# A change to a kernel

A Trainium2 kernel in Tile for eight cores. Each change is traced through the code before it is run; then its result is given, and at the end why.

## The inputs

From the reference program:

~~~python
kernel_name = 'mk_early_fusion_d1_tok_img768_r4_5a510f'
~~~

The reference program's inputs, by name, type and shape, before any split over the cores:

~~~text
x: bfloat16 [32, 3, 96, 96]
txt: bfloat16 [32, 77, 192]
L0_tok_offset_w: bfloat16 [512, 3, 16, 16]
L0_tok_offset_b: bfloat16 [512]
L0_tok_dconv_w: bfloat16 [192, 3, 16, 16]
L0_tok_bn_gamma: bfloat16 [192]
L0_tok_bn_beta: bfloat16 [192]
L0_attn_W_qkv: bfloat16 [192, 576]
L0_attn_b_qkv: bfloat16 [576]
L0_ffn_slots: bfloat16 [64, 192]
L0_ffn_scale: bfloat16 [64]
L0_ffn_fc1_weight: bfloat16 [64, 192, 768]
L0_ffn_fc1_bias: bfloat16 [64, 768]
L0_ffn_fc2_weight: bfloat16 [64, 768, 192]
L0_ffn_fc2_bias: bfloat16 [64, 192]
L0_ffn_norm_weight: bfloat16 [192]
~~~

## The kernel

This version passes the check below.

~~~python
import numpy as np
import ml_dtypes
import concourse.bass as bass
from concourse import mybir
from concourse.libnrt import PhysicalAddress
from concourse.replica_groups import get_dma_mask_from_physical, logical_to_physical_core_id
BF = mybir.dt.bfloat16
F32 = mybir.dt.float32
I32 = mybir.dt.int32
ACT = mybir.ActivationFunctionType
ALU = mybir.AluOpType
AX = mybir.AxisListType
ENG = mybir.EngineType
GROUPS = [list(range(8))]
CORES = ("core_a", "core_b", "hbm")
NB = 4
R = 2
XP = 100
TXT = 77
WP = 96
IMG = 36
T = IMG + TXT
D = 192
D1 = D + 1
EPS = 1e-5
LOGEXP = "natural_log_exp_and_others"
GELU = "gelu_and_others"
def input_shard_spec():
    return {
        "x": (CORES, None, None, None),
        "txt": (CORES, None, None),
        "L0_ffn_fc1_weight": (CORES, None, None),
        "L0_ffn_fc1_bias": (CORES, None),
        "L0_ffn_fc2_weight": (CORES, None, None),
        "L0_ffn_fc2_bias": (CORES, None),
    }
C_ID, C_SEL, C_NSEL, C_MASK, C_PERM = 0, 128, 224, 320, 320 + T
C_END = C_PERM + T + 1
def _constants():
    real = np.array([(i % 6) * 6 + 2 * (i // 6 % 3) + i // 18 for i in range(IMG)] + list(range(IMG, T)))
    t, s = real[:, None], real[None, :]
    mask = np.where(s >= t, np.float32(0.99) ** np.maximum(s - t, 0).astype(np.float32), 0.0) / np.sqrt(np.float32(D))
    c = np.zeros((128, C_END), dtype=np.float32)
    c[:, :128] = np.eye(128)
    c[:T, C_MASK:C_MASK + T] = mask
    for b in range(NB):
        for ho in range(6):
            for q in range(4):
                c[b * 24 + ho * 4 + q, C_SEL + q * 24 + ho * 4 + b] = 1.0
    c[:, C_NSEL:C_NSEL + 96] = -c[:, C_SEL:C_SEL + 96]
    c[np.arange(T), C_PERM + real] = 1.0
    return c.astype(ml_dtypes.bfloat16)
def kernel(tc, ins, outs):
    nc = tc.nc
    V, S, P, G = nc.vector, nc.scalar, nc.tensor, nc.gpsimd
    out = outs[0]
    x, txt = ins["x"], ins["txt"]
    consts_d = nc.inline_tensor(_constants(), name="consts")
    with tc.tile_pool(name="sb", bufs=1) as sb, \
            tc.tile_pool(name="wk", bufs=4) as wk, \
            tc.tile_pool(name="ps", bufs=1, space=bass.MemoryType.PSUM) as ps, \
            tc.tile_pool(name="hbm", bufs=1, space=bass.MemoryType.DRAM) as hbm, \
            tc.manual_schedule(engines={ENG.Activation, ENG.DVE, ENG.PE, ENG.SP, ENG.Pool}):
        def bank(n=512, dt=F32, parts=128, name="t"):
            return ps.tile([parts, n], dt, name=name, tag="t", bufs=3)
        def one(tag, n=512, parts=128):
            return ps.tile([parts, n], F32, name=tag, tag=tag)
        st = sb.tile([WP, 3, 768], BF, name="st")
        V.memset(st[:, :, 0:192], 0.0)
        V.memset(st[:, 2:3, 576:768], 0.0)
        G.memset(st[:, 0:2, 576:768], 0.0)
        zt = sb.tile([128, 512], BF, name="zt")
        V.memset(zt[:], 0.0)
        cst = sb.tile([128, C_END], BF, name="cst")
        ow = sb.tile([128, 4, 768], BF, name="ow")
        owd = [ins["L0_tok_offset_w"][i * 256:(i + 1) * 256].rearrange("(q o) c h w -> o q (c h w)", q=2) for i in range(2)]
        nc.sync.dma_start(out=ow[:, 0:2, :], in_=owd[0])
        nc.scalar.dma_start(out=cst[:, 0:C_NSEL], in_=consts_d[:, 0:C_NSEL])
        ident = cst[:, 0:128]
        mask = cst[:T, C_MASK:C_MASK + T]
        sel = cst[:WP, C_SEL:C_SEL + 96]
        nsel = cst[:WP, C_NSEL:C_NSEL + 96]
        perm = cst[:T, C_PERM:C_PERM + T + 1]
        for b in range(NB):
            eng = (nc.sync, nc.scalar)[b % 2]
            p0 = b * 24
            xb = x[b].rearrange("c h w -> c (h w)")
            src = bass.AP(tensor=xb.tensor, offset=xb[0:1, 2 * 96:2 * 96 + 1].offset, ap=[[384, 22], [9216, 3], [1, 768]])
            eng.dma_start(out=st[p0 + 1:p0 + 23], in_=src)
        xe = x.rearrange("b c h w -> b c (h w)")
        G.dma_start(out=st[0:WP:24, :, 192:768], in_=xe[:, :, 0:576])
        G.dma_start(out=st[23:WP:24, :, 0:576], in_=xe[:, :, 90 * 96:96 * 96])
        nc.sync.dma_start(out=ow[:, 2:4, :], in_=owd[1])
        S.preload_act_table_set(LOGEXP)
        owT = sb.tile([97, 8, 512], BF, name="owT")
        nc.sync.dma_start(out=cst[:, C_NSEL:], in_=consts_d[:, C_NSEL:])
        nc.sync.dma_start(out=owT[96:97, 0, :], in_=ins["L0_tok_offset_b"].rearrange("(a n) -> a n", a=1))
        ofz = sb.tile([128, 4, 6, WP], BF, name="ofz")
        G.memset(ofz[:], 0.0)
        txs = sb.tile([TXT, NB, D], BF, name="txs")
        nc.sync.dma_start(out=txs[:], in_=txt.rearrange("b t d -> t b d"))
        dw = sb.tile([96, 2, 768], BF, name="dw")
        nc.sync.dma_start(out=dw[:], in_=ins["L0_tok_dconv_w"].rearrange("(h o) c y x -> o h (c y x)", h=2))
        wq = sb.tile([97, 2, 577], BF, name="wq")
        G.memset(wq[96:97, 1, :], 0.0)
        nc.sync.dma_start(out=wq[:96, :, 0:576], in_=ins["L0_attn_W_qkv"].rearrange("(h p) n -> p h n", h=2))
        nc.sync.dma_start(out=wq[96:97, 0, 0:576], in_=ins["L0_attn_b_qkv"].rearrange("(a n) -> a n", a=1))
        htok = sb.tile([T, NB, D1], BF, name="htok")
        gb = sb.tile([96, 2, 2], BF, name="gb")
        nc.sync.dma_start(out=gb[:, 0, :], in_=ins["L0_tok_bn_gamma"].rearrange("(h p) -> p h", h=2))
        nc.sync.dma_start(out=gb[:, 1, :], in_=ins["L0_tok_bn_beta"].rearrange("(h p) -> p h", h=2))
        nw = sb.tile([T, D], BF, name="nw")
        nc.sync.dma_start(out=nw[:], in_=ins["L0_ffn_norm_weight"].rearrange("(a n) -> a n", a=1).to_broadcast([T, D]))
        b2 = sb.tile([8, D], BF, name="b2")
        nc.sync.dma_start(out=b2[:], in_=ins["L0_ffn_fc2_bias"][:, :])
        w1 = sb.tile([97, 8, 2, 768], BF, name="w1")
        w2 = sb.tile([128, 8, 6, D], BF, name="w2")
        nc.sync.dma_start(out=w1[96:97, :, 0, :], in_=ins["L0_ffn_fc1_bias"].rearrange("(a s) n -> a s n", a=1))
        for s in range(8):
            nc.sync.dma_start(out=w1[:96, s], in_=ins["L0_ffn_fc1_weight"][s].rearrange("(h p) o -> p h o", h=2))
        for s in range(8):
            nc.sync.dma_start(out=w2[:, s], in_=ins["L0_ffn_fc2_weight"][s].rearrange("(j p) o -> p j o", j=6))
        epsv = sb.tile([128, 10], F32, name="epsv")
        eps_at = {}
        def const(val):
            if val not in eps_at:
                eps_at[val] = len(eps_at)
                V.memset(epsv[:, eps_at[val]:eps_at[val] + 1], val)
            return eps_at[val]
        SQ = float(np.sqrt(192.0))
        for val in (0.0, -1.0, EPS, EPS * EPS / (1 + EPS), D * EPS, float(np.log(SQ)), -float(np.log(SQ)), 1e-30):
            const(val)
        def rsqrt(dst, src, eps, np_, gain=1.0):
            i, g = const(eps), const(0.0 if gain == 1.0 else float(np.log(gain)))
            S.activation(dst, src, ACT.Ln, bias=epsv[:np_, i:i + 1])
            S.activation(dst, dst, ACT.Exp, scale=-0.5, bias=epsv[:np_, g:g + 1])
        def keep_warm(n, cols=512, tag="sacc0"):
            w = one(tag) if tag else bank()
            for _ in range(n):
                P.matmul(w[:, 0:cols], zt[:, 0:128], zt[:, 0:cols], start=True, stop=True, skip_group_check=True)
        ones = sb.tile([T, 128], BF, name="ones")
        V.memset(ones[:], 1.0)
        onef = sb.tile([128, 1], F32, name="onef")
        V.memset(onef[:], 1.0)
        XD = sb.tile([WP, 8, 3, XP], BF, name="XD")
        YD = sb.tile([WP, 7, 3, XP], BF, name="YD")
        XY = sb.tile([WP, 7, 3, XP], BF, name="XY")
        for t_ in (XD, YD):
            f = t_[:].rearrange("p r c w -> p (r c) w")
            V.memset(f[:, :, 0:R], 0.0)
            V.memset(f[:, :, R + 95:XP], 0.0)
        xT = sb.tile([97, 6, 2, 4, 24], BF, name="xT")
        G.memset(xT[96:97, :, 0, 0, :], 1.0)
        slots = sb.tile([64, D], BF, name="slots")
        G.dma_start(out=slots[:], in_=ins["L0_ffn_slots"][:, :])
        sscale = sb.tile([64, 1], BF, name="sscale")
        G.dma_start(out=sscale[:], in_=ins["L0_ffn_scale"].rearrange("(s a) -> s a", a=1))
        dwr = sb.tile([96, 2, 832], BF, name="dwr")
        V.memset(dwr[:, :, 0:64], 0.0)
        xh = sb.tile([97, 2, NB, T], BF, name="xh")
        V.memset(xh[96:97, 0], 1.0)
        yr = sb.tile([97, 8, 2, 8, NB], BF, name="yr")
        V.memset(yr[96:97, :, 0], 1.0)
        wT = sb.tile([128, 16, D], BF, name="wT")
        V.memset(wT[:, 8:16], 0.0)
        qT = sb.tile([96, 2, NB, T], BF, name="qT")
        kT = sb.tile([96, 2, NB, T], BF, name="kT")
        s1 = sb.tile([TXT, 2, NB], F32, name="s1")
        g1 = sb.tile([TXT, NB], F32, name="g1")
        junk = sb.tile([T, D], BF, name="junk")
        xt1 = sb.tile([TXT, NB, D], BF, name="xt1")
        ssq = sb.tile([64, 1], F32, name="ssq")
        sj = sb.tile([64, D], BF, name="sj")
        sl = sb.tile([64, D], BF, name="sl")
        slT = sb.tile([96, 2, 64], BF, name="slT")
        nm = sb.tile([TXT, NB], F32, name="nm")
        wm = sb.tile([97, 2], F32, name="wm")
        b2T = sb.tile([128, 2, 8], BF, name="b2T")
        nws = sb.tile([T, D], BF, name="nws")
        def conv_weights():
            for h in range(2):
                G.tensor_copy(dwr[:, h, 64:].rearrange("o (y c x) -> o y c x", c=3, y=16),
                              dw[:, h].rearrange("o (c y x) -> o y c x", c=3, y=16))
            starts = [64 + q * 192 for q in range(4)] + [128 + q * 192 for q in range(4)] + [j * 192 for j in range(5)]
            pts = []
            for k0, k1 in ((0, 5), (5, 8), (8, 13)):
                pts.append(bank(1024, BF))
                for k in range(k0, k1):
                    n = min(128, 832 - starts[k])
                    for h in range(2):
                        o0 = (k - k0) * 192 + h * 96
                        P.transpose(pts[-1][:n, o0:o0 + 96], dwr[:, h, starts[k]:starts[k] + n], ident[:96, :96])
            return pts
        def conv_weights_out(pts):
            wTf = wT[:].rearrange("p k o -> p (k o)")
            S.copy(wTf[:, 0:960], pts[0][:, 0:960])
            S.copy(wTf[:, 960:1536], pts[1][:, 0:576])
            S.copy(wTf[0:64, 1536:2304], pts[2][0:64, 192:960])
            S.copy(wTf[64:128, 2304:3072], pts[2][64:128, 0:768])
        def text_sum(b):
            S.activation(junk[:TXT], txs[:, b], ACT.Copy, accum_out=s1[:, 0, b:b + 1])
        def text_centre():
            S.mul(nm[:], s1[:, 0], -1.0 / D)
            for b in range(NB):
                S.activation(txc[:, b, 0:D], txs[:, b], ACT.Identity, bias=nm[:, b:b + 1])
            for b in range(NB):
                S.activation(junk[:TXT], txc[:, b, 0:D], ACT.Square, accum_out=s1[:, 1, b:b + 1])
            S.mul(txc[:, :, D], nm[:], -1.0)
            nc.sync.dma_start(out=htok[IMG:T], in_=txc[:])
        def text_rstd():
            rsqrt(g1[:], s1[:, 1], D * EPS, TXT, SQ)
        def text_norm():
            for b in range(NB):
                S.mul(xt1[:, b], txc[:, b, 0:D], g1[:, b:b + 1])
            S.activation(sl[:], slots[:], ACT.Copy, scale=ssq[:])
            S.mul(nws[:], nw[:], float((1.0 + EPS) ** -0.5))
        def centre_v():
            wv = wq[:, :, 384:576]
            V.tensor_reduce(wm[:], wv, axis=AX.X, op=ALU.add)
            V.tensor_scalar(wm[:], wm[:], 1.0 / D, None, op0=ALU.mult)
            V.tensor_sub(wv, wv, wm[:].unsqueeze(2).to_broadcast([97, 2, D]))
            V.tensor_copy(wq[:, :, 576], wm[:])
        def text_transpose():
            pt = bank(1024, BF)
            for h in range(2):
                for b in range(NB):
                    o0 = (h * NB + b) * 78
                    P.transpose(pt[:96, o0:o0 + TXT], xt1[:, b, h * 96:(h + 1) * 96], ident[:TXT, :TXT])
            pu = bank(1024, BF)
            for h in range(2):
                P.transpose(pu[:96, h * 64:h * 64 + 64], sl[:, h * 96:(h + 1) * 96], ident[:64, :64])
            P.transpose(pu[:, 128:136], b2[:, 0:128], ident[:8, :8])
            P.transpose(pu[:, 136:144], b2[:, 64:192], ident[:8, :8])
            return pt, pu
        def text_out(pt, pu):
            S.copy(xh[:96, :, :, IMG:T], pt[:96, 0:8 * 78].rearrange("p (h b t) -> p h b t", h=2, b=NB)[:, :, :, 0:TXT])
            S.copy(slT[:].rearrange("p h s -> p (h s)"), pu[:96, 0:128])
            S.copy(b2T[:].rearrange("p i s -> p (i s)"), pu[:, 128:144])
        def text_qk(which):
            dst = (qT, kT)[which]
            pqs = []
            for h in range(2):
                pqs.append(one(("off0", "sacc2")[h], NB * TXT, 96) if which else bank(NB * TXT, parts=96))
                for c in range(2):
                    kk = 97 - c
                    o0 = which * D + h * 96
                    P.matmul(pqs[h][:], wq[:kk, c, o0:o0 + 96], xh[:kk, c, :, IMG:T], start=c == 0, stop=c == 1)
            def out_copy(copy):
                for h in range(2):
                    copy(dst[:, h, :, IMG:T], pqs[h][:].rearrange("p (b t) -> p b t", b=NB))
            return out_copy
        keep_warm(5, tag=None)
        owr = sb.tile([128, 4, 768], BF, name="owr", tag="owr")
        owp = {}
        def transpose_weights(o):
            V.tensor_copy(owr[:, o].rearrange("o (y c x) -> o y c x", c=3, y=16),
                          ow[:, o].rearrange("o (c y x) -> o y c x", c=3, y=16))
            owp[o] = bank(1024, BF) if o > 1 else ps.tile([128, 1024], BF, name="owp%d" % o, tag="off%d" % o)
            for k in range(8):
                P.transpose(owp[o][:96, k * 128:(k + 1) * 128], owr[:, o, k * 96:(k + 1) * 96], ident)
        def offset_weights(o):
            (V.tensor_copy if o % 2 else S.copy)(owT[:96, :, o * 128:(o + 1) * 128],
                                                 owp[o][:96, :].rearrange("p (k o) -> p k o", k=8))
        for o in range(2):
            transpose_weights(o)
        def spread(t4):
            return t4[:].rearrange("p w h (y c x) -> p (h y) c w x", y=2, c=3)
        def win(t, r0, c0):
            return t[:, r0:r0 + 4, :, c0:c0 + 96].rearrange("p y c (w x) -> p y c w x", w=6)
        xacc = [one("sacc%d" % i) for i in range(3)]
        def patches_out(pr):
            flat = pr[:].rearrange("p w h n -> p (w h n)")
            for i in range(12):
                n = min(128, 1152 - i * 96)
                o0 = (i % 4) * 96
                P.matmul(xacc[i // 4][:n, o0:o0 + 96], flat[:, i * 96:i * 96 + n], sel, start=True, stop=True,
                         skip_group_check=True)
        sacc = []
        def accumulate(pr, first, last, m, blocks=range(9)):
            flat = pr[:].rearrange("p w h n -> p (w h n)")
            for i in blocks:
                o0 = (i % 5) * 96
                P.matmul(sacc[i // 5][:, o0:o0 + 96], flat[:, i * 128:(i + 1) * 128], m,
                         start=first and i % 5 == 0, stop=last, skip_group_check=True)
        pr0 = sb.tile([WP, 6, 2, 96], BF, name="pr0")
        str_ = st[:].rearrange("p c (r w x) -> p r c w x", r=8, w=6)
        stv = st[:].rearrange("p c (r w) -> p c r w", r=8)
        offset_weights(0)
        G.tensor_sub(YD[:, :, :, R:R + 96].rearrange("p r c w -> p c r w"), stv[:, :, 1:8], stv[:, :, 0:7])
        for k in range(4):
            V.tensor_copy(spread(pr0)[:, k], str_[:, R + k])
        offset_weights(1)
        patches_out(pr0)
        keep_warm(2, tag=None)
        for i in (1, 0, 2):
            (V.tensor_copy if i == 1 else S.copy)(
                xT[:96, 2 * i:2 * i + 2].rearrange("p a b c d -> p (a b c d)"), xacc[i][:96, 0:384])
        offp = []
        d = sb.tile([WP, 2, 384], BF, name="d")
        def offsets_out(qo, first=True, last=True):
            for wo in range(6):
                i = (qo * 6 + wo) * WP
                n = min(128, 24 * WP - i)
                P.matmul(offp[wo // 4][:n, (wo % 4) * 128:(wo % 4 + 1) * 128],
                         ofz[:].rearrange("p a w n -> p (a w n)")[:, i:i + n], ident,
                         start=first and qo == 0 and wo % 4 == 0, stop=last and qo == 3, skip_group_check=True)
        def offsets_in(qo):
            pt = bank(144)
            k = 0
            for q in range(4):
                for kh in range(2):
                    kk = 97 if k == 0 else 96
                    P.matmul(pt[:], owT[:kk, k, qo * 128:(qo + 1) * 128], xT[:kk, :, kh, q, :],
                             start=k == 0, stop=k == 7)
                    k += 1
            return (ofz[:, qo].rearrange("p w (b h q) -> p w h b q", b=4, h=6)[:, :, :, :, qo],
                    pt[:].rearrange("p (w h b) -> p w h b", w=6, h=6))
        taken = offsets_in(0)
        S.copy(*taken)
        transpose_weights(2)
        transpose_weights(3)
        V.tensor_sub(XD[:, :, :, R:R + 95].rearrange("p r c w -> p c r w"), stv[:, :, :, 1:96], stv[:, :, :, 0:95])
        V.tensor_copy(XD[:, :, :, R - 1:R].rearrange("p r c w -> p c r w"), stv[:, :, :, 0:1])
        V.tensor_scalar(XD[:, :, :, R + 95:R + 96].rearrange("p r c w -> p c r w"), stv[:, :, :, 95:96], -1.0, None, op0=ALU.mult)
        offset_weights(2)
        offset_weights(3)
        V.tensor_sub(XY[:, :, :, 0:XP - 1], XD[:, 1:8, :, 0:XP - 1], XD[:, 0:7, :, 0:XP - 1])
        centre_v()
        offp += [one("off0"), one("off1")]
        for qo in range(4):
            if qo < 3:
                taken = offsets_in(qo + 1)
            offsets_out(qo)
            if qo < 3:
                S.copy(*taken)
        sacc += [one("sacc0"), one("sacc1")]
        accumulate(pr0, True, False, sel)
        cw = conv_weights()
        keep_warm(2, tag="sacc2")
        text_sum(0)
        dv = d[:].rearrange("p y (k w j) -> p y k w j", k=4, w=6)
        for yx in range(2):
            S.copy(dv[:, yx, :, 0:4], offp[0][:WP, 0:512].rearrange("p (w k j y) -> p y k w j", w=4, k=4, j=16)[:, yx])
            V.tensor_copy(dv[:, yx, :, 4:6], offp[1][:WP, 0:256].rearrange("p (w k j y) -> p y k w j", w=2, k=4, j=16)[:, yx])
        rp = sb.tile([WP, 4, 2, 384], BF, name="rp")
        V.tensor_scalar(rp[:, 0], d[:], 0.0, 1.0, op0=ALU.max, op1=ALU.min)
        V.tensor_scalar(rp[:, 1], d[:], 0.0, -1.0, op0=ALU.min, op1=ALU.max)
        m1 = const(-1.0)
        S.activation(rp[:, 2], d[:], ACT.Relu, bias=epsv[:WP, m1:m1 + 1])
        S.activation(rp[:, 3], d[:], ACT.Relu, scale=-1.0, bias=epsv[:WP, m1:m1 + 1])
        far = sb.tile([WP, 2], F32, name="far")
        both = sb.tile([WP, 2, 384], BF, name="both")
        bjunk = sb.tile([WP, 2, 384], BF, name="bjunk")
        bprod = sb.tile([WP, 384], BF, name="bprod")
        def far_flags():
            S.activation(both[:], d[:], ACT.Abs)
            S.activation(both[:], both[:], ACT.Relu, bias=epsv[:WP, m1:m1 + 1])
            S.activation(bjunk[:], both[:], ACT.Relu, bias=epsv[:WP, m1:m1 + 1], accum_out=far[:, 1:2])
        def far_both():
            V.tensor_mul(bprod[:], both[:, 0], both[:, 1])
            S.activation(bjunk[:, 0], bprod[:], ACT.Copy, accum_out=far[:, 0:1])
        fs = sb.tile([1, 2], F32, name="fs")
        fi = sb.tile([1, 1], I32, name="fi")
        def far_sum():
            farp.append(bank(2, parts=1))
            P.matmul(farp[0][:], onef[:WP], far[:], start=True, stop=True)
        def far_level():
            V.tensor_scalar(fs[:], farp[0][:], 0.0, None, op0=ALU.is_gt)
            V.scalar_tensor_tensor(fi[:], fs[:, 1:2], 2.0, fs[:, 0:1], op0=ALU.mult, op1=ALU.add)
        farp, levels = [], []
        def load_level():
            levels.append(nc.values_load(fi[0:1, 0:1], min_val=0, max_val=3))
        txc = sb.tile([TXT, NB, D1], BF, name="txc", tag="owr")
        def text_rest():
            for b in (1, 2, 3):
                text_sum(b)
            S.activation(sj[:], slots[:], ACT.Square, accum_out=ssq[:])
            text_centre()
        def slots_floor():
            V.tensor_scalar(ssq[:], ssq[:], 1e-10, None, op0=ALU.max)
            rsqrt(ssq[:], ssq[:], 0.0, 64)
        def slots_scale():
            V.tensor_mul(ssq[:], ssq[:], sscale[:])
        gaps = {0: far_flags, 1: text_rest, 3: far_both, 5: lambda: (slots_floor(), conv_weights_out(cw), text_rstd()),
                9: far_sum, 10: slots_scale, 11: far_level, 12: load_level, 13: text_norm}
        shift = [0, -1, 1, -2]
        wgt = sb.tile([WP, 4, 4, 384], BF, name="wgt")
        def cross(i, j):
            return win(XY, R + shift[i], R + shift[j]), wgt[:, i, j, :], (i == 3) != (j == 3)
        def weights(i, j0, j1):
            V.tensor_mul(wgt[:, i, j0:j1], rp[:, j0:j1, 1, :], rp[:, i, 0, :].unsqueeze(1).to_broadcast([WP, j1 - j0, 384]))
        def spread_weights(w):
            return w.rearrange("p (k w x) -> p k w x", k=4, w=6).unsqueeze(2).to_broadcast([WP, 4, 3, 6, 16])
        def product(eng, term, name, half=None):
            img, w, neg = term
            pr = wk.tile([WP, 6, 2, 96], BF, name=name, bufs=2 if eng is G else 4)
            wb = spread_weights(w)
            if half is None:
                eng.tensor_mul(spread(pr), img, wb)
            else:
                eng.tensor_mul(spread(pr)[:, 0:3], img[:, 0:3], wb[:, 0:3])
                half.tensor_mul(spread(pr)[:, 3:4], img[:, 3:4], wb[:, 3:4])
            return pr, nsel if neg else sel
        xs_ = [(win(XD, R, R + shift[j]), rp[:, j, 1, :], j == 3) for j in range(4)]
        ys_ = [(win(YD, R + shift[j], R), rp[:, j, 0, :], j == 3) for j in range(4)]
        on_pool = [(None, ys_[1]), (None, ys_[2]), (None, ys_[3]), (1, cross(1, 2)), (1, cross(1, 3)), (2, cross(2, 1))]
        have = {None}
        on_vec = [xs_[0], xs_[1], ys_[0], (0, 0, 4), cross(0, 0), cross(0, 1), (1, 0, 4), xs_[2], xs_[3], cross(0, 2), cross(0, 3),
                  (2, 0, 2), cross(1, 0), cross(1, 1), (3, 0, 2), cross(2, 0), cross(3, 0), cross(3, 1)]
        tv, tp, n = 0.0, 0.0, 0
        pooled = []
        def feed_pool(count):
            nonlocal tp
            for _ in range(count):
                tp += 2.45
                pooled.append((tp, product(G, on_pool.pop(0)[1], "prp")))
        def drain_pool(now):
            while pooled and pooled[0][0] <= now:
                pr, m = pooled.pop(0)[1]
                accumulate(pr, False, False, m)
        feed_pool(2)
        for item in on_vec:
            if len(item) == 3 and isinstance(item[0], int):
                weights(*item)
                have.add(item[0])
                tv += 0.9
                continue
            tv += 0.68
            pr, m = product(V, item, "pr")
            drain_pool(tv)
            accumulate(pr, False, False, m)
            if on_pool and len(pooled) < 2 and on_pool[0][0] in have:
                feed_pool(1)
            keep_warm(1, 192, tag="sacc2")
            if n in gaps:
                gaps[n]()
            n += 1
        assert not on_pool
        drain_pool(1e9)
        def far_samples():
            fb = sb.tile([WP, 6144], F32, name="fb", tag="og")
            d32, cur, hat = (fb[:, i * 768:(i + 1) * 768].rearrange("p (y n) -> p y n", y=2) for i in range(3))
            acc, tmp = (fb[:, 2304 + i * 1152:3456 + i * 1152].rearrange("p (w h n) -> p w h n", w=6, h=2) for i in range(2))
            for half in range(2):
                for qo in range(4):
                    oz, op_ = offsets_in(qo)
                    if half:
                        V.tensor_sub(oz, op_, oz)
                    else:
                        V.tensor_copy(oz, op_)
                for qo in range(4):
                    offsets_out(qo, half == 0, half == 1)
            d3 = d32.rearrange("p y (k w j) -> p y k w j", k=4, w=6)
            for yx in range(2):
                V.tensor_copy(d3[:, yx, :, 0:4], offp[0][:WP, 0:512].rearrange("p (w k j y) -> p y k w j", w=4, k=4, j=16)[:, yx])
                V.tensor_copy(d3[:, yx, :, 4:6], offp[1][:WP, 0:256].rearrange("p (w k j y) -> p y k w j", w=2, k=4, j=16)[:, yx])
            V.tensor_scalar(d32, d32, 97.0, -97.0, op0=ALU.min, op1=ALU.max)
            top = sb.tile([WP, 1], F32, name="top")
            topb = sb.tile([WP, 1], BF, name="topb")
            V.tensor_reduce(top[:], d32.rearrange("p y n -> p (y n)"), axis=AX.X, op=ALU.max, apply_absolute_value=True)
            V.tensor_copy(topb[:], top[:])
            pt = bank(WP, parts=1)
            P.matmul(pt[:], topb[:], ident[:WP, :WP], start=True, stop=True)
            mf = sb.tile([1, 1], F32, name="mf")
            mi = sb.tile([1, 1], I32, name="mi")
            mb_ = sb.tile([1, 1], BF, name="mb_")
            ms = sb.tile([WP, 1], F32, name="ms")
            V.tensor_reduce(mf[:], pt[:], axis=AX.X, op=ALU.max)
            V.tensor_scalar(mf[:], mf[:], 2.5, 97.0, op0=ALU.add, op1=ALU.min)
            V.tensor_copy(mi[:], mf[:])
            V.tensor_copy(mb_[:], mi[:])
            pt = bank(1, parts=WP)
            P.matmul(pt[:], ones[0:1, :WP], mb_[:], start=True, stop=True)
            V.tensor_copy(ms[:], pt[:])
            reach = nc.values_load(mi[0:1, 0:1], min_val=0, max_val=97)
            FP, PW = 97, 290
            FN = 112640
            xpad = hbm.tile([12, FN], BF, name="xpad")
            xi = xpad[:, FP * PW:FP * PW + 96 * PW].rearrange("c (h w) -> c h w", w=PW)[:, :, FP:FP + 96]
            wide = xpad[:].rearrange("c n -> (c n)").rearrange("(p n) -> p n", p=128)
            for n0 in range(0, 10560, 512):
                n1_ = min(10560, n0 + 512)
                nc.sync.dma_start(out=wide[:, n0:n1_], in_=zt[:, 0:n1_ - n0])
            nc.sync.dma_start(out=xi, in_=x.rearrange("b c h w -> (b c) h w"))
            wn = wgt[:].rearrange("p i j n -> p (i j n)")
            V.memset(wn, 0.0)
            V.memset(acc, 0.0)
            V.tensor_scalar(cur[:, 0], d32[:, 0], ms[:], None, op0=ALU.add)
            span = reach * 2 + 1
            with tc.For_i(0, span, 1) as i:
                V.scalar_tensor_tensor(hat[:, 0], cur[:, 0], -1.0, cur[:, 0], op0=ALU.mult, op1=ALU.max)
                V.tensor_scalar(hat[:, 0], hat[:, 0], -1.0, 1.0, op0=ALU.mult, op1=ALU.add)
                V.tensor_scalar(cur[:, 0], cur[:, 0], -1.0, None, op0=ALU.add)
                V.tensor_scalar(cur[:, 1], d32[:, 1], ms[:], None, op0=ALU.add)
                with tc.For_i(0, span, 1) as j:
                    at = (i + FP - reach) * PW + (j + FP - reach)
                    for b in range(NB):
                        nc.sync.dma_start(
                            out=wn[b * 24:b * 24 + 24, 0:3480].rearrange("p (c f) -> p c f", c=3),
                            in_=xpad[b * 3:b * 3 + 3, bass.ds(at, 96 * PW)].rearrange("c (p f) -> p c f", p=24))
                    V.scalar_tensor_tensor(hat[:, 1], cur[:, 1], -1.0, cur[:, 1], op0=ALU.mult, op1=ALU.max)
                    V.tensor_scalar(hat[:, 1], hat[:, 1], -1.0, 1.0, op0=ALU.mult, op1=ALU.add)
                    V.tensor_scalar(cur[:, 1], cur[:, 1], -1.0, None, op0=ALU.add)
                    V.tensor_scalar(hat[:, 1], hat[:, 1], 0.0, None, op0=ALU.max)
                    V.scalar_tensor_tensor(hat[:, 1], hat[:, 0], 0.0, hat[:, 1], op0=ALU.max, op1=ALU.mult)
                    V.tensor_mul(tmp.rearrange("p w h (y c x) -> p (h y) c w x", y=2, c=3),
                                 wn[:, 0:3480].rearrange("p (c r w) -> p r c w", c=3, r=4)[:, :, :, 0:96].rearrange(
                                     "p r c (w x) -> p r c w x", w=6),
                                 hat[:, 1].rearrange("p (k w x) -> p k w x", k=4, w=6).unsqueeze(2).to_broadcast([WP, 4, 3, 6, 16]))
                    V.tensor_add(acc, acc, tmp)
            pr = wk.tile([WP, 6, 2, 96], BF, name="pr")
            V.tensor_copy(pr[:], acc)
            accumulate(pr, True, True, sel)
        level = levels[0]
        with tc.If(level > 0, preferred_fallthrough_block=True) as corners:
            for i in (2, 3):
                weights(i, 2, 4)
            late, m = product(G, cross(2, 2), "prp", V)
            for i, j in ((2, 3), (3, 2)):
                pr, mj = product(V, cross(i, j), "pr")
                accumulate(pr, False, False, mj)
            pr = wk.tile([WP, 6, 2, 96], BF, name="pr")
            img, w, neg = cross(3, 3)
            assert not neg
            wb = spread_weights(w)
            accumulate(late, False, False, m)
            for w0, w1_ in ((0, 4), (4, 6)):
                V.tensor_mul(spread(pr)[:, :, :, w0:w1_], img[:, :, :, w0:w1_], wb[:, :, :, w0:w1_])
                accumulate(pr, False, True, sel, range(w0 * 3 // 2, w1_ * 3 // 2))
        with corners.Else():
            keep_warm(6, tag="sacc2")
        with tc.If(level > 1, preferred_fallthrough_block=False):
            far_samples()
        sT = sb.tile([128, 9, 96], BF, name="sT")
        S.copy(sT[:, 0:5].rearrange("p i n -> p (i n)"), sacc[0][:, 0:480])
        V.tensor_copy(sT[:, 5:9].rearrange("p i n -> p (i n)"), sacc[1][:, 0:384])
        text_out(*text_transpose())
        yp = [one("off1", 144), one("sacc1", 144)]
        wTf = wT[:].rearrange("p k o -> p (k o)")
        for h in range(2):
            for par in range(2):
                for q in range(4):
                    for k, blk in ((4 * par + q, 2 * par), (8 + 4 * par + q, 1)):
                        o0 = k * D + h * 96
                        n = 96 if h else 128
                        P.matmul(yp[h][:n, par * 72:par * 72 + 72], wTf[:, o0:o0 + n], sT[:, blk:9:3, q * 24:(q + 1) * 24],
                                 start=q == 0 and blk != 1, stop=q == 3 and blk == 1)
        yp = [y[:96] for y in yp]
        bst = sb.tile([96, 12], F32, name="bst")
        bsr = sb.tile([96, 8, 12], F32, name="bsr")
        for h in range(2):
            V.bn_stats(bst[:, h * 6:(h + 1) * 6], yp[h])
        text_out_q = text_qk(0)
        text_out_k = text_qk(1)
        text_out_q(S.copy)
        S.preload_act_table_set(GELU)
        text_out_k(S.copy)
        keep_warm(8, tag="sacc0")
        halves = sb.tile([96, 2], F32, name="halves")
        V.memset(halves[:], -0.5)
        with tc.collective(replica_groups=GROUPS, shared_outs=[bsr[:]], sems=1) as cc:
            inc = cc.remote_dma_broadcast_einops(bsr[:], bst[:], remote_sem=cc.sems[0], repeat="R p f -> S p R f")
            cc.wait_inc(cc.sems[0], inc, acquire=[bsr[:]])
        T1 = T + 1
        U = T1 // 2
        og = sb.tile([U, 8, NB, 2 * D], BF, name="og", tag="og")
        mv = sb.tile([96, 2, 2], F32, name="mv")
        for h in range(2):
            V.bn_aggr(mv[:, h], bsr[:, :, h * 6:(h + 1) * 6])
        bsc = sb.tile([96, 2], F32, name="bsc")
        bbi = sb.tile([96, 2], F32, name="bbi")
        mg = sb.tile([96, 2], F32, name="mg")
        V.tensor_scalar(bsc[:], mv[:, :, 1], EPS, None, op0=ALU.add)
        G.tensor_tensor(bsc[:], bsc[:], halves[:], op=ALU.pow)
        G.memset(og[:, 0:2], 0.0)
        V.scalar_tensor_tensor(mg[:], mv[:, :, 0], -1.0, gb[:, 0, :], op0=ALU.mult, op1=ALU.mult)
        V.tensor_mul(bbi[:], mg[:], bsc[:])
        V.tensor_add(bbi[:], bbi[:], gb[:, 1, :])
        V.tensor_mul(bsc[:], bsc[:], gb[:, 0, :])
        hT = sb.tile([96, 2, NB, IMG], BF, name="hT")
        for h in range(2):
            S.activation(hT[:, h].rearrange("p b i -> p i b"), yp[h].rearrange("p (i b) -> p i b", b=NB),
                         ACT.Gelu, bias=bbi[:, h:h + 1], scale=bsc[:, h:h + 1])
        S.preload_act_table_set(LOGEXP)
        NI = NB * IMG
        sm = bank(NI, parts=96)
        for h in range(2):
            P.matmul(sm[:], ones[:96, :96], hT[:, h], start=h == 0, stop=h == 1)
        keep_warm(3, tag="sacc1")
        xc = sb.tile([97, 2, NI], BF, name="xc")
        sq = sb.tile([96, 2, NI], BF, name="sq")
        for h in range(2):
            V.scalar_tensor_tensor(xc[:96, h], sm[:], -1.0 / D, hT[:, h].rearrange("p b t -> p (b t)"), op0=ALU.mult, op1=ALU.add)
        V.tensor_mul(sq[:], xc[:96], xc[:96])
        pqk = [one(t_, 2 * NI, 96) for t_ in ("off0", "sacc2")]
        def image_qk(which, c):
            kk = 97 - c
            for h in range(2):
                o0 = which * D + h * 96
                P.matmul(pqk[which][:, h * NI:(h + 1) * NI], wq[:kk, c, o0:o0 + 96], xc[:kk, c],
                         start=h == 0 and c == 1, stop=c == 0, skip_group_check=True)
        vr = bank(NI)
        for h in range(2):
            P.matmul(vr[:], ones[:96, :128], sq[:, h], start=h == 0, stop=h == 1)
        for which in range(2):
            image_qk(which, 1)
        pm = bank(NB, parts=IMG)
        for b in range(NB):
            for h in range(2):
                P.matmul(pm[:, b:b + 1], hT[:, h, b, :], ones[:96, 0:1], start=h == 0, stop=h == 1)
        pt = bank(1024, BF)
        for b in range(NB):
            for h in range(2):
                P.transpose(pt[:IMG, b * D + h * 96:b * D + h * 96 + 96], xc[:96, h, b * IMG:(b + 1) * IMG], ident[:96, :96])
        rs = sb.tile([128, NI], F32, name="rs")
        ie, ig, im = const(D * EPS), const(float(np.log(SQ))), const(-float(np.log(SQ)))
        S.activation(rs[:], vr[:], ACT.Ln, bias=epsv[:, ie:ie + 1])
        S.activation(xc[96:97, 0], rs[96:97], ACT.Exp, scale=0.5, bias=epsv[96:97, im:im + 1])
        S.activation(rs[:96], rs[:96], ACT.Exp, scale=-0.5, bias=epsv[:96, ig:ig + 1])
        for which in range(2):
            image_qk(which, 0)
        rsb = rs[:96].rearrange("p (b t) -> p b t", b=NB)
        for which, dst in ((0, qT), (1, kT)):
            V.tensor_mul(dst[:, :, :, 0:IMG], pqk[which][:].rearrange("p (h b t) -> p h b t", h=2, b=NB),
                         rsb.unsqueeze(1).to_broadcast([96, 2, NB, IMG]))
        for bb in (slice(0, 2), slice(2, 4)):
            G.tensor_mul(xh[:96, :, bb, 0:IMG], xc[:96].rearrange("p h (b t) -> p h b t", b=NB)[:, :, bb],
                         rsb[:, bb].unsqueeze(1).to_broadcast([96, 2, 2, IMG]))
        G.memset(og[:, 2:8], 0.0)
        S.copy(htok[0:IMG, :, 0:D], pt[:IMG, 0:NB * D].rearrange("p (b d) -> p b d", b=NB))
        S.mul(htok[0:IMG, :, D], pm[:], 1.0 / D)
        pairs = ((0, 1), (2, 3))
        v = sb.tile([T, NB, D1], BF, name="v")
        pp = sb.tile([T, NB, T], BF, name="pp")
        keep_warm(2, tag="sacc1")
        scps, pvs = [], []
        def values(pr2):
            pvs.append(one("sacc%d" % pr2, 2 * D1, T))
            for i, b in enumerate(pairs[pr2]):
                for c in range(2):
                    kk = 97 - c
                    P.matmul(pvs[pr2][:, i * D1:(i + 1) * D1], xh[:kk, c, b, :], wq[:kk, c, 384:577], start=c == 0, stop=c == 1)
            S.copy(v[:, 2 * pr2:2 * pr2 + 2].rearrange("p b d -> p (b d)"), pvs[pr2][:])
        values(0)
        for pr2, bs in enumerate(pairs):
            scps.append(bank(2 * T, parts=T))
            for i, b in enumerate(bs):
                for c in range(2):
                    P.matmul(scps[pr2][:, i * T:(i + 1) * T], kT[:, c, b, :], qT[:, c, b, :], start=c == 0, stop=c == 1)
            V.tensor_mul(pp[:, bs[0]:bs[0] + 2], scps[pr2][:].rearrange("p (b s) -> p b s", b=2),
                         mask.unsqueeze(1).to_broadcast([T, 2, T]))
        values(1)
        h2p = [one("off0", parts=T), one("off1", parts=T)]
        for pr2, bs in enumerate(pairs):
            for i, b in enumerate(bs):
                o = h2p[pr2][:, i * D1:(i + 1) * D1]
                P.matmul(o, ident[:T, :T], htok[:, b, :], start=True, stop=False)
                P.matmul(o, pp[:, b, :], v[:, b, :], start=False, stop=True)
        keep_warm(8, tag="sacc1")
        h2 = sb.tile([T, NB, D], BF, name="h2")
        hm = sb.tile([T, NB], F32, name="hm")
        vs = sb.tile([T, 2 * NB], F32, name="vs")
        un = sb.tile([T, NB, D], BF, name="un")
        xn = sb.tile([T, NB, D], BF, name="xn")
        ju = sb.tile([T, 3, D], BF, name="ju")
        nrm = sb.tile([T, NB], F32, name="nrm")
        dgt = sb.tile([T, NB, T], BF, name="dgt")
        tokT = sb.tile([96, 2, NB, T], BF, name="tokT")
        def hc(pr2):
            return h2p[pr2][:, 0:2 * D1].rearrange("p (b d) -> p b d", b=2)
        def var_sum(b):
            S.activation(junk[:], hc(b // 2)[:, b % 2, 0:D], ACT.Square, accum_out=vs[:, b:b + 1])
        for pr2, bs in enumerate(pairs):
            V.tensor_mul(un[:, bs[0]:bs[0] + 2], hc(pr2)[:, :, 0:D], nws[:].unsqueeze(1).to_broadcast([T, 2, D]))
        for b in (2, 3, 1):
            V.scalar_tensor_tensor(ju[:, b - 1], un[:, b], 1.0, un[:, b], op0=ALU.mult, op1=ALU.mult,
                                   accum_out=vs[:, NB + b:NB + b + 1])
        var_sum(0)
        S.activation(junk[:], un[:, 0], ACT.Square, accum_out=vs[:, NB:NB + 1])
        for b in (1, 2, 3):
            var_sum(b)
        i0, i1 = const(EPS * EPS / (1 + EPS)), const(1e-30)
        S.activation(vs[:, NB:], vs[:, NB:], ACT.Ln, bias=epsv[:T, i1:i1 + 1])
        S.activation(vs[:, 0:NB], vs[:, 0:NB], ACT.Ln, scale=1.0 / D, bias=epsv[:T, i0:i0 + 1])
        S.activation(vs[:], vs[:], ACT.Exp, scale=-0.5)
        V.scalar_tensor_tensor(nrm[:], vs[:, 0:NB], 1e5, vs[:, NB:], op0=ALU.mult, op1=ALU.min)
        tkp = []
        for b in range(NB):
            if b % 2:
                S.activation(dgt[:, b], ident[:T, :T], ACT.Copy, scale=nrm[:, b:b + 1])
            else:
                V.tensor_scalar(dgt[:, b], ident[:T, :T], nrm[:, b:b + 1], None, op0=ALU.mult)
        for pr2, bs in enumerate(pairs):
            tkp.append(bank(4 * T, parts=96))
            for i, b in enumerate(bs):
                for h in range(2):
                    o0 = (h * 2 + i) * T
                    P.matmul(tkp[pr2][:, o0:o0 + T], un[:, b, h * 96:(h + 1) * 96], dgt[:, b], start=True, stop=True)
            (V.tensor_copy if pr2 else S.copy)(tokT[:, :, bs[0]:bs[0] + 2, :],
                                               tkp[pr2][:].rearrange("p (h b t) -> p h b t", h=2, b=2))
        keep_warm(1, tag="sacc1")
        lst = [bank(2 * T, parts=64) for _ in range(2)]
        lts = [one("sacc0", 256, T), one("sacc2", 256, T)]
        dm = sb.tile([64, NB], F32, name="dm")
        dg = sb.tile([64, NB, 64], BF, name="dg")
        for pr2, bs in enumerate(pairs):
            bb = slice(bs[0], bs[0] + 2)
            for c in range(2):
                P.matmul(lst[pr2][:], slT[:, c, :], tokT[:, c, bb, :], start=c == 0, stop=c == 1)
            V.tensor_reduce(dm[:, bb], lst[pr2][:].rearrange("p (b t) -> p b t", b=2), axis=AX.X, op=ALU.max, negate=True)
        for b in range(NB):
            for c in range(2):
                P.matmul(lts[0][:, b * 64:(b + 1) * 64], tokT[:, c, b, :], slT[:, c, :], start=b == 0 and c == 0, stop=False,
                         skip_group_check=True)
        keep_warm(1, tag="sacc1")
        for bs in pairs:
            bb = slice(bs[0], bs[0] + 2)
            V.tensor_mul(dg[:, bb], ident[:64, :64].unsqueeze(1).to_broadcast([64, 2, 64]),
                         dm[:, bb].unsqueeze(2).to_broadcast([64, 2, 64]))
            for b in bs:
                P.matmul(lts[0][:, b * 64:(b + 1) * 64], ones[:64, :T], dg[:, b, :], start=False, stop=b == NB - 1,
                         skip_group_check=True)
        for b in range(NB):
            V.tensor_scalar(xn[:, b], un[:, b], vs[:, b:b + 1], None, op0=ALU.mult)
        for b in range(NB):
            for c in range(2):
                P.matmul(lts[1][:, b * 64:(b + 1) * 64], tokT[:, c, b, :], slT[:, c, :], start=c == 0, stop=c == 1)
        de = sb.tile([T, NB, 64], BF, name="de")
        S.activation(de[:].rearrange("p b s -> p (b s)"), lts[0][:], ACT.Exp)
        dsp = bank(256, parts=96)
        P.matmul(dsp[:], ones[:T, :96], de[:].rearrange("p b s -> p (b s)"), start=True, stop=True)
        yps = bank(512, parts=96)
        for h in range(2):
            for b in range(NB):
                o0 = (h * NB + b) * 64
                P.matmul(yps[:, o0:o0 + 64], xn[:, b, h * 96:(h + 1) * 96], de[:, b, :], start=True, stop=True)
        dsr = sb.tile([96, 256], F32, name="dsr")
        S.activation(dsr[:], dsp[:], ACT.Ln)
        S.activation(dsr[:], dsr[:], ACT.Exp, scale=-1.0)
        keep_warm(5, tag="sacc0")
        cm = sb.tile([T, NB], F32, name="cm")
        V.tensor_reduce(cm[:], lts[1][:].rearrange("p (b s) -> p b s", b=NB), axis=AX.X, op=ALU.max, negate=True)
        ys = sb.tile([96, 8, 2, 8, NB], BF, name="ys")
        for h in range(2):
            V.tensor_mul(ys[:, :, h].rearrange("p S s b -> p b S s"),
                         yps[:, h * 256:(h + 1) * 256].rearrange("p (b S s) -> p b S s", b=NB, S=8),
                         dsr[:].rearrange("p (b S s) -> p b S s", b=NB, S=8))
        with tc.collective(replica_groups=GROUPS, shared_outs=[yr[:]], sems=1) as cc:
            inc = cc.remote_dma_broadcast_einops(
                yr[:96].rearrange("p R h s b -> p R (h s b)"), ys[:].rearrange("p S h s b -> p S (h s b)"),
                remote_sem=cc.sems[0], rearrange="R p S f -> S p R f")
            cc.wait_inc(cc.sems[0], inc, acquire=[yr[:]])
        ce = sb.tile([T, NB, 64], BF, name="ce")
        cs = sb.tile([T, NB], F32, name="cs")
        cn = sb.tile([T, NB, 64], BF, name="cn")
        for b in range(NB):
            S.activation(ce[:, b], lts[1][:, b * 64:(b + 1) * 64], ACT.Exp, bias=cm[:, b:b + 1], accum_out=cs[:, b:b + 1])
        S.preload_act_table_set(GELU)
        V.reciprocal(cs[:], cs[:])
        V.tensor_mul(cn[:], ce[:], cs[:].unsqueeze(2).to_broadcast([T, NB, 64]))
        cT = sb.tile([64, NB, T1], BF, name="cT")
        pt = bank(512, parts=64)
        for b in range(NB):
            P.matmul(pt[:, b * T1:(b + 1) * T1], cn[:, b], perm, start=True, stop=True)
        V.tensor_copy(cT[:].rearrange("p b t -> p (b t)"), pt[:, 0:NB * T1])
        for i in range(2):
            V.tensor_copy(hm[:, 2 * i:2 * i + 2], hc(i)[:, :, D])
            V.tensor_tensor(h2[:, 2 * i:2 * i + 2], hc(i)[:, :, 0:D], hm[:, 2 * i:2 * i + 2].unsqueeze(2).to_broadcast([T, 2, D]),
                            op=ALU.add)
        hg = sb.tile([128, 8, 6, 32], BF, name="hg", tag="owr")
        for sp in range(4):
            f1 = bank()
            for si in range(2):
                s = 2 * sp + si
                for j in range(6):
                    o0 = si * 192 + j * 32
                    for c in range(2):
                        kk = 97 - c
                        P.matmul(f1[:, o0:o0 + 32], w1[:kk, s, c, j * 128:(j + 1) * 128],
                                 yr[:kk, :, c, s, :], start=c == 0, stop=c == 1)
            S.activation(hg[:, 2 * sp:2 * sp + 2].rearrange("p s j b -> p (s j b)"), f1[:, 0:384], ACT.Gelu)
        cuts = ((0, 0, 128), (64, 64, 64))
        y2s = [sb.tile([128, 8, 8, NB], BF, name="y2s%d" % i) for i in range(2)]
        y2r = [sb.tile([128, 8, 8, NB], BF, name="y2r%d" % i) for i in range(2)]
        y2c = sb.tile([64, NB, D], BF, name="y2c")
        def combine(b, d0, d1):
            for k in range(2):
                P.matmul(fos[b][:, k * D + d0:k * D + d1], cT[:, b, k:T1:2], y2c[:, b, d0:d1], start=False, stop=k == 1 and d1 == D,
                         skip_group_check=True)
        with tc.collective(replica_groups=GROUPS, shared_outs=[y2r[0][:], y2r[1][64:128]], sems=2) as cc:
            for i, (d0, p0, n) in enumerate(cuts):
                y2p = bank(256)
                for s in range(8):
                    for j in range(6):
                        P.matmul(y2p[:, s * 32:(s + 1) * 32], w2[:, s, j, d0:d0 + 128], hg[:, s, j, :],
                                 start=j == 0, stop=j == 5)
                V.tensor_add(y2s[i][p0:].rearrange("p S s b -> p s S b"),
                             y2p[p0:].rearrange("p (s S b) -> p s S b", s=8, S=8),
                             b2T[p0:, i].unsqueeze(2).unsqueeze(3).to_broadcast([n, 8, 8, NB]))
                inc = cc.remote_dma_broadcast_einops(
                    y2r[i][p0:].rearrange("p R s b -> p R (s b)"), y2s[i][p0:].rearrange("p S s b -> p S (s b)"),
                    remote_sem=cc.sems[i], rearrange="R p S f -> S p R f")
            fos = [one(t_, parts=U) for t_ in ("sacc0", "sacc1", "sacc2", "off0")]
            for b in range(NB):
                for k in range(2):
                    P.matmul(fos[b][:, k * D:(k + 1) * D], perm[:, k:T1:2], h2[:, b, :], start=k == 0, stop=False,
                             skip_group_check=True)
            for i in range(2):
                cc.wait_inc(cc.sems[i], inc, acquire=[y2r[i][cuts[i][1]:]])
        for i, (d0, p0, n) in enumerate(cuts):
            pt = bank(512, BF, parts=64)
            for b in range(NB):
                P.transpose(pt[:, b * n:(b + 1) * n], y2r[i][p0:, :, :, b].rearrange("p R s -> p (R s)"), ident[p0:, p0:])
            V.tensor_copy(y2c[:, :, i * 128:i * 128 + n], pt[:, 0:NB * n].rearrange("p (b d) -> p b d", b=NB))
            if i == 0:
                for b in range(NB):
                    combine(b, 0, 128)
        ot = sb.tile([U, NB, 2, D], BF, name="ot")
        def to_root(arm, r):
            base = arm.logical - arm.logical % 8
            root = logical_to_physical_core_id(base, arm.node_id_4)
            return root, get_dma_mask_from_physical(logical_to_physical_core_id(base + r, arm.node_id_4), root)
        with tc.collective(replica_groups=GROUPS, shared_outs=[og[:]], sems=NB) as cc:
            for b in range(NB):
                combine(b, 128, D)
                (V.tensor_copy if b % 2 else S.copy)(ot[:, b].rearrange("p k d -> p (k d)"), fos[b][:, 0:2 * D])
            for arm in tc.SwitchCoreId([ENG.Pool]):
                rank = arm.logical % 8
                if rank:
                    root, mask_ = to_root(arm, rank)
                    pa = PhysicalAddress.from_phys(root, node_id=arm.node_id_4)
                    for i in range(NB):
                        cc.remote_dma(og[:, rank, i], ot[:, i].rearrange("p k d -> p (k d)"), remote_sem=cc.sems[i], pid=pa.pnc, routing_id=pa.rid, dma_engine_mask=mask_)
                else:
                    cc.wait_entry_barrier(synchronizes=[og[:]])
                    total = sum(to_root(arm, r)[1].bit_count() for r in range(1, 8))
                    for i in range(NB):
                        cc.wait_inc(cc.sems[i], total, acquire=[og[:, 1:8, i]])
        ow_ = out[:, :, :].tensor
        for b in range(NB):
            eng = (nc.sync, nc.scalar)[b % 2]
            eng.dma_start(out=bass.AP(tensor=ow_, offset=b * T * D, ap=[[2 * D, U - 1], [1, 2 * D]]),
                          in_=ot[0:U - 1, b].rearrange("p k d -> p (k d)"))
        nc.sync.dma_start(out=out[0:NB, T - 1:T, :].rearrange("b t d -> t b d"), in_=ot[U - 1:U, :, 0, :])
        for b in range(NB):
            src = bass.AP(tensor=ow_, offset=(NB + b) * T * D, ap=[[2 * D, U - 1], [NB * T * D, 7], [1, 2 * D]])
            (nc.sync, nc.scalar)[b % 2].dma_start(out=src, in_=og[0:U - 1, 1:8, b, :])
        nc.sync.dma_start(out=out[NB:, T - 1:T, :].rearrange("b t d -> t b d"),
                          in_=og[U - 1:U, 1:8, :, 0:D].rearrange("p r b d -> p (r b) d"))
~~~

## The check

Each version is built for the chip and then run in the instruction-level simulator with its race detector on. The run must end, and the outputs must be finite and agree with the reference within bounds. A version can fail by a data race, a semaphore race, a deadlock, NaN or inf, wrong values, a read of memory that it has not written, or a refusal by the build. The simulator fills memory that was never written with NaN and refuses most reads of bytes that still belong to an earlier tile. Tile gives a tile its slot at its first write; tiles of one tag take their slots in the order in which the code first writes them, while other ready work may be reordered; a deadlock over slots is found when the kernel is built.

## Change 1, to the kernel above

~~~diff
--- before.py
+++ after.py
@@ -184,7 +184,7 @@
             starts = [64 + q * 192 for q in range(4)] + [128 + q * 192 for q in range(4)] + [j * 192 for j in range(5)]
             pts = []
             for k0, k1 in ((0, 5), (5, 8), (8, 13)):
-                pts.append(bank(1024, BF))
+                pts.append(ps.tile([128, 1024], BF, name="cw%d" % k0, tag="off%d" % (k0 == 8)) if k0 else bank(1024, BF))
                 for k in range(k0, k1):
                     n = min(128, 832 - starts[k])
                     for h in range(2):
@@ -335,13 +335,13 @@
                 S.copy(*taken)
         sacc += [one("sacc0"), one("sacc1")]
         accumulate(pr0, True, False, sel)
-        cw = conv_weights()
         keep_warm(2, tag="sacc2")
         text_sum(0)
         dv = d[:].rearrange("p y (k w j) -> p y k w j", k=4, w=6)
         for yx in range(2):
             S.copy(dv[:, yx, :, 0:4], offp[0][:WP, 0:512].rearrange("p (w k j y) -> p y k w j", w=4, k=4, j=16)[:, yx])
             V.tensor_copy(dv[:, yx, :, 4:6], offp[1][:WP, 0:256].rearrange("p (w k j y) -> p y k w j", w=2, k=4, j=16)[:, yx])
+        cw = conv_weights()
         rp = sb.tile([WP, 4, 2, 384], BF, name="rp")
         V.tensor_scalar(rp[:, 0], d[:], 0.0, 1.0, op0=ALU.max, op1=ALU.min)
         V.tensor_scalar(rp[:, 1], d[:], 0.0, -1.0, op0=ALU.min, op1=ALU.max)
@@ -381,8 +381,9 @@
             rsqrt(ssq[:], ssq[:], 0.0, 64)
         def slots_scale():
             V.tensor_mul(ssq[:], ssq[:], sscale[:])
-        gaps = {0: far_flags, 1: text_rest, 3: far_both, 5: lambda: (slots_floor(), conv_weights_out(cw), text_rstd()),
-                9: far_sum, 10: slots_scale, 11: far_level, 12: load_level, 13: text_norm}
+        gaps = {0: far_flags, 1: text_rest, 3: far_both, 5: lambda: (slots_floor(), text_rstd()),
+                8: lambda: (far_sum(), slots_scale(), text_norm()), 10: far_level, 11: load_level,
+                12: lambda: (text_out(*text_transpose()), conv_weights_out(cw))}
         shift = [0, -1, 1, -2]
         wgt = sb.tile([WP, 4, 4, 384], BF, name="wgt")
         def cross(i, j):
@@ -439,6 +440,7 @@
         drain_pool(1e9)
         def far_samples():
             fb = sb.tile([WP, 6144], F32, name="fb", tag="og")
+            offp[:] = [one("off0"), one("off1")]
             d32, cur, hat = (fb[:, i * 768:(i + 1) * 768].rearrange("p (y n) -> p y n", y=2) for i in range(3))
             acc, tmp = (fb[:, 2304 + i * 1152:3456 + i * 1152].rearrange("p (w h n) -> p w h n", w=6, h=2) for i in range(2))
             for half in range(2):
@@ -534,7 +536,7 @@
         sT = sb.tile([128, 9, 96], BF, name="sT")
         S.copy(sT[:, 0:5].rearrange("p i n -> p (i n)"), sacc[0][:, 0:480])
         V.tensor_copy(sT[:, 5:9].rearrange("p i n -> p (i n)"), sacc[1][:, 0:384])
-        text_out(*text_transpose())
+        keep_warm(1, tag="sacc2")
         yp = [one("off1", 144), one("sacc1", 144)]
         wTf = wT[:].rearrange("p k o -> p (k o)")
         for h in range(2):
~~~

### Trace

1. The diff in order.
   - `conv_weights`: group k0=0 stays on tag "t". k0=5 becomes tile "cw5" on tag "off0", and k0=8 becomes "cw8" on "off1".
   - `cw = conv_weights()` moves below the `dv` copies.
   - `gaps`: `far_sum`, `slots_scale` and `text_norm` go to 8, `far_level` to 10, `load_level` to 11. `text_out(*text_transpose())` then `conv_weights_out(cw)` go to 12.
   - `far_samples` re-creates `offp` on "off0"/"off1".
   - The late `text_out` becomes `keep_warm(1, tag="sacc2")`.

2. Space. PSUM tags are "t" with 3 slots plus sacc0, sacc1, sacc2, off0, off1, so 8 banks. A [128,1024] BF tile is 2048 bytes, one bank, like the F32 512 tile. No bank is added, and SBUF does not grow.

3. Are off0/off1 free when cw5/cw8 are first written? `offp[0]` is last read by the two `S.copy(dv[:, yx, :, 0:4]...)` and `offp[1]` by the two `V.tensor_copy`. Both now precede `conv_weights()`, so the PE transposes wait for those four reads. ACT needs nothing from the transposes to reach them: `text_sum(0)` reads only `txs`. No cycle follows.

4. Contents of the three tiles.
   - k=0..4 starts at 64, 256, 448, 640, 128, each n=128, filling columns 0:960.
   - k=5..7 starts at 320, 512, 704, n=128 (832-704=128), filling 0:576.
   - k=8..12 starts at 0, 192, 384, 576, 768, the last n=64. The reads `[0:64,192:960]` and `[64:128,0:768]` stay within written areas, since the short k=12 block fills rows 0:64 of columns 768:960.
   The copies out therefore read only written words. Output dtype equals the BF input, as a transpose requires.

5. Do the gaps still run? `on_vec` has 18 entries, four of them weights, so n runs 0..13. Trip 0 runs `far_flags`, trip 8 the new lambda, trip 12 the text and conv block; trip 13 has no gap. Every key is reached.

6. Data order at trip 8. `far_sum` needs `far[:,1]` (trip 0) and `far[:,0]` (trip 3). `slots_scale` multiplies `ssq` after `slots_floor` (trip 5). `text_norm` reads `g1` (trip 5), `txc` (trip 1) and the scaled `ssq`, written just before it in code. Trip 10 writes `fi`, and trip 11 loads it. The tile dependencies follow code order, so no stale value is met.

7. Slots of "t" at trip 12: can text and conv block each other? cw0 holds one slot until `conv_weights_out`, after `text_out` on ACT. `farp` takes a second at trip 8, with its last read `far_level` at trip 10. `pt` takes the third and `pu` needs one more. If `pu` were forced onto cw0's slot, `text_out` would wait for `pu` and `pu` for the later copy. Slots come from a free pool, however: farp's was freed by the trip-10 read, so cw0, `pt` and `pu` make exactly three. No other "t" tile is requested between conv and trip 12, since the loop's `keep_warm` uses sacc2. The suspicion closes on `far_level` preceding `text_transpose`.

8. Text block inputs. `xt1` and `sl` come from trip 8, `b2` from its DMA. `xh[:96,:,:,IMG:T]`, `slT` and `b2T` are written earlier than before and read only later. Row 96 of `xh` still has its memset. `wT` is written at trip 12 and read by the `yp` matmuls after the Ifs.

9. Engine cycles. PE at trip 12 waits for ACT's `text_norm`, which waits for Vector's `slots_scale`. Vector's products wait for `pr` buffers that earlier PE accumulations release. Each arrow points backwards in code, so no loop closes.

10. `far_samples`. Without new tiles `offp` would still name the first off0/off1 tiles, whose slots cw5 and cw8 need. `offp[:] =` changes the list in place, and `offsets_out` reads that list. Half 0 starts with `first and qo == 0 and wo % 4 == 0`, so wo=0 opens off0 and wo=4 opens off1. By the Trainium skill's PSUM page that start clears the bits of the whole bank over the quadrants written, so the other columns overwrite what the transposes left. Half 1 accumulates. cw5/cw8 were read at trip 12, before the If. The body already allocated `bank(144)` tiles conditionally, so tiles on the one-slot tags can be allocated there in the same way.

11. After the Ifs, `yp[0]` takes off1 and `text_qk(1)` takes off0 and sacc2. The holders of off1 and off0 just before are cw8, cw5 or the conditional tiles, all with earlier last reads. The added `keep_warm` writes sacc2 from initialised `zt`.

12. Weighed: no fault found. The riskiest access is `pu`'s first write at trip 12 while cw0 is unread; farp's release after `far_level` closes it. Second is off0/off1 reuse across the If. The forecast is a pass.

Verdict before the run: it passes the check (chance of passing: 84 in 100).

### Result

The version passed the check.

## Why change 1 passed

A near version deadlocked:

~~~text
concourse.bass_interp.DeadlockException: Deadlock detected!
Tile cw8_405 (needed by I-406, InstMatmult from kernel.py::192) is waiting for a slot of tag 'off0' of pool 'ps' (bufs=1); all of that tag's slots are held by cw5_398.
Tile pr_517 (needed by I-518, InstTensorTensor from kernel.py::400) is waiting for a slot of tag 'pr' (without tag= or offset=, a tile's tag is its name) of pool 'wk' (bufs=4); all of that tag's slots are held by pr_433, pr_449, pr_477, pr_491.
[cut]
~~~

From that version to this one:

~~~diff
--- before.py
+++ after.py
@@ -185,5 +185,5 @@
             pts = []
             for k0, k1 in ((0, 5), (5, 8), (8, 13)):
-                pts.append(ps.tile([128, 1024], BF, name="cw%d" % k0, tag="off%d" % (k0 // 5 - 1)) if k0 else bank(1024, BF))
+                pts.append(ps.tile([128, 1024], BF, name="cw%d" % k0, tag="off%d" % (k0 == 8)) if k0 else bank(1024, BF))
                 for k in range(k0, k1):
                     n = min(128, 832 - starts[k])
~~~

The place that breaks most easily is the tag of the two conv tiles. `conv_weights()` writes three PSUM tiles before the product loop, and `conv_weights_out(cw)` reads them only in gap 12. All three therefore stay live across most of the loop. "off0" and "off1" have one slot each, so `cw5` and `cw8` need different tags. `"off%d" % (k0 == 8)` gives "off0" for k0 = 5 and "off1" for k0 = 8.

The near version wrote `k0 // 5 - 1`, which is 0 for both values. Its message agrees: `cw8_405` waits for tag 'off0', held by `cw5_398`. The copy that would free `cw5` comes after `cw8` in the code. The kernel is under `tc.manual_schedule` with the PE listed, so the accumulations written after the transposes likely stay behind them on the PE. That fits the second message line: `pr_517` waits while four earlier `pr` tiles hold all 4 slots. The rule, that a one-slot tag admits its next tile only after the holder is released, comes from the message.

The other reuses also hold: the `dv` copies precede `conv_weights()`, and `far_level` frees a "t" slot before `pu` needs it.

On a chip. No chip run of this version is shown, and a pass in the simulator leaves that open.

The trace in hindsight. Step 1 read the tags correctly, and step 3 showed both banks free of `offp`. Together they decide the case, though no step says outright that `cw5` and `cw8` live until trip 12 and so cannot share a tag. Step 12 instead named `pu`'s first write as the riskiest access; that is a real risk, and step 7 closes it. Step 7 relied on slots coming from a free pool; the pass fits that, since `pu` got a slot while cw0 was unread. Step 10's reuse of off0/off1 inside the If builds, but whether a run entered `far_samples` is not shown.

To carry over. When tiles are moved onto one-slot PSUM tags and their reads are put off to a later gap, evaluate the tag expression for every loop value and check that no two tiles live at once get the same tag.
